# A change to a kernel

A Trainium2 kernel in raw Bass for eight cores. Each change is traced through the code before it is run; then its result is given, and at the end why.

## The inputs

From the reference program:

~~~python
kernel_name = 'mk_seq_postln_d1_jaxref_1024_821260'
def setup_inputs(seed: int = 0):
    np.random.seed(seed)
    _w = jnp.asarray
    def _L0_attn_setup():
        import jax, jax.numpy as jnp
        import numpy as np
        from math import sqrt
        DIM, RANK, NHEADS = (1024, 64, 16)
        B, T = (2, 2048)
        key = jax.random.key(seed)
        kx, kq, kk, kv = jax.random.split(key, 4)
        QK_a = sqrt(6.0 / (RANK + DIM))
        VO_a = sqrt(6.0 / (NHEADS * DIM + DIM))
        x = jax.random.normal(kx, (B, T, DIM), dtype=jnp.float32)
        Q = jax.random.uniform(kq, (NHEADS, RANK, DIM), jnp.float32, -QK_a, QK_a)
        K = jax.random.uniform(kk, (NHEADS, RANK, DIM), jnp.float32, -QK_a, QK_a)
        VO = jax.random.uniform(kv, (NHEADS, DIM, DIM), jnp.float32, -VO_a, VO_a)
        return {'x': x, 'Q': Q, 'K': K, 'VO': VO}
    _L0_attn_in = _L0_attn_setup()
    def _L0_ffn_setup():
        import jax, jax.numpy as jnp
        import numpy as np
        D_MODEL, D_FF, RANK = (1024, 4096, 256)
        B, S = (4, 4096)
        key = jax.random.key(seed)
        ks = jax.random.split(key, 7)
        return {'x': jax.random.normal(ks[0], (B, S, D_MODEL), dtype=jnp.float32), 'U1': jax.random.normal(ks[1], (D_MODEL, RANK), dtype=jnp.float32) * 0.02, 'V1': jax.random.normal(ks[2], (RANK, D_FF), dtype=jnp.float32) * 0.02, 'b1': jnp.zeros((D_FF,), dtype=jnp.float32), 'U2': jax.random.normal(ks[3], (D_FF, RANK), dtype=jnp.float32) * 0.02, 'V2': jax.random.normal(ks[4], (RANK, D_MODEL), dtype=jnp.float32) * 0.02, 'b2': jnp.zeros((D_MODEL,), dtype=jnp.float32)}
    _L0_ffn_in = _L0_ffn_setup()
    _d = {
        "L0_attn_x": _L0_attn_in["x"],
        "L0_attn_Q": _L0_attn_in["Q"],
        "L0_attn_K": _L0_attn_in["K"],
        "L0_attn_VO": _L0_attn_in["VO"],
        "L0_ffn_U1": _L0_ffn_in["U1"],
        "L0_ffn_V1": _L0_ffn_in["V1"],
        "L0_ffn_b1": _L0_ffn_in["b1"],
        "L0_ffn_U2": _L0_ffn_in["U2"],
        "L0_ffn_V2": _L0_ffn_in["V2"],
        "L0_ffn_b2": _L0_ffn_in["b2"],
    }
    _x0 = _d["L0_attn_x"]
    _d["L0_attn_x"] = jax.random.normal(jax.random.fold_in(jax.random.key(seed), 1), (4, 4096, 1024), dtype=_x0.dtype)
    del _x0
    return _d
~~~

## The kernel

This version passes the check below. Parts that the changes do not touch are left out, as marked.

~~~python
import contextlib
import numpy as np
import concourse.bass as bass
import concourse.mybir as mybir
from concourse.bass_utils import run_bass_kernel_spmd
F32 = mybir.dt.float32
BF = mybir.dt.bfloat16
ACT = mybir.ActivationFunctionType
ALU = mybir.AluOpType
D = 1024
T = 4096
TQ = 2048
NH = 16
R = 64
NB = 4
TB = 512
NTT = TB // 128
NUC = T // 128
NDC = D // 128
DFF = 4096
RK = 256
NFT = DFF // 128
EPS = 1e-5
QK_SCALE = 1.0 / 32.0
NM = NB * NH
NQ = 8 * NM
LEAD = 12
NST = 16
def build_nc():
    nc = bass.Bass("TRN2", target_bir_lowering=False)
    x = nc.dram_tensor("x", [T, D], F32, kind="ExternalInput").ap()
    q_in = nc.dram_tensor("q", [NH, R, D], F32, kind="ExternalInput").ap()
    k_in = nc.dram_tensor("k", [NH, R, D], F32, kind="ExternalInput").ap()
    vo_in = nc.dram_tensor("vo", [NH, D, D], F32, kind="ExternalInput").ap()
    u1_in = nc.dram_tensor("u1", [D, RK], F32, kind="ExternalInput").ap()
    v1_in = nc.dram_tensor("v1", [RK, DFF], F32, kind="ExternalInput").ap()
    b1_in = nc.dram_tensor("b1", [DFF], F32, kind="ExternalInput").ap()
    u2_in = nc.dram_tensor("u2", [DFF, RK], F32, kind="ExternalInput").ap()
    v2_in = nc.dram_tensor("v2", [RK, D], F32, kind="ExternalInput").ap()
    b2_in = nc.dram_tensor("b2", [D], F32, kind="ExternalInput").ap()
    xk_d = nc.dram_tensor("xk_d", [NH // 2, 2, 128, T // 2], BF, kind="Internal").ap()
    xq_d = nc.dram_tensor("xq_d", [NH // 2, 128, TQ], BF, kind="Internal").ap()
    et_d = nc.dram_tensor("et_d", [2, NTT, 128, T // 2], BF, kind="Internal").ap()
    h1_d = nc.dram_tensor("h1_d", [TQ, D], F32, kind="Internal").ap()
    hb_d = nc.dram_tensor("hb_d", [TQ, D], BF, kind="Internal").ap()
    y = nc.dram_tensor("y", [TQ, D], F32, kind="ExternalOutput").ap()
    sem = nc.alloc_semaphore
    with contextlib.ExitStack() as stA:
        x_tok = stA.enter_context(nc.sbuf_tensor("x_tok", [128, NUC * D], BF))
        order = [("k", 0)] + [("x", j) for j in range(4)] + [("k", 1)]
        for pr in range(8):
            order += [("K", 0, pr)]
            order += [("k", pr + 2)] if pr < 6 else []
            order += [("x", pr)] if pr >= 4 else []
        for pr in range(8):
            order += [("K", 1, pr)]
            order += [("q", (pr - 1) // 2)] if pr in (1, 3, 5) else []
        for pr in range(8):
            order += [("Q", 0, pr), ("Q", 1, pr)]
            order += [("q", pr + 3)] if pr < 5 else []
            order += [("x", 8 + pr - 4)] if pr >= 4 else []
        for pr in range(8):
            order += [("K", 2, pr), ("x", 12 + pr), ("Q", 2, pr)]
        rest = [("K", i, pr) for pr in range(1, 8) for i in range(3, 8)]
        rest += [("Q", 3, pr) for pr in range(8)]
        fill = [("K", 3, 0), ("K", 4, 0)] + rest[:2]
        order += [fill[0], ("x", 20), ("x", 21), fill[1], ("x", 22), ("x", 23),
                  fill[2], ("x", 24), ("x", 25), ("K", 5, 0), ("x", 26), ("x", 27),
                  fill[3], ("x", 28), ("x", 29), ("K", 6, 0), ("x", 30), ("x", 31)]
        rest = rest[2:]
        order += [rest[0], rest[5], ("K", 7, 0)]
        rest = rest[1:5] + rest[6:]
        n_early = len([t for t in order if t[0] in "KQ"])
        late = []
        for j, t in enumerate(rest):
            if j >= 5 and (j - 5) % 3 == 0 and (j - 5) // 3 < LEAD:
                late.append(("B", (j - 5) // 3))
            late.append(t)
        order = order + late
        tile_no = {t: n for n, t in enumerate(t for t in order if t[0] in "kqx")}
        proj_no = {t: n for n, t in enumerate(t for t in order if t[0] in "KQ")}
        NPJ = len(proj_no)
        NSL = 8
        NXT = 5
        def stored(e, n):
            if n < n_early:
                e.wait_ge(s_sl[n % NSL], 16 * (n // NSL + 1))
            else:
                first = n_early + (n % NSL - n_early) % NSL
                e.wait_ge(s_sw[n % NSL], 16 * ((n - first) // NSL + 1))
        def evicted(e, n):
            if n < n_early:
                e.wait_ge(s_pje, n + 1)
            else:
                e.wait_ge(s_pjl, n - n_early + 1)
        def store(e, t):
            n, (kind, i, pr) = proj_no[t], t
            evicted(e, n)
            if kind == "K":
                dst = xk_d[pr, i // 4, :, (i % 4) * 512:(i % 4 + 1) * 512]
            else:
                dst = xq_d[pr, :, i * 512:(i + 1) * 512]
            return dst
        def last_use(i):
            return max(n for t, n in proj_no.items() if t[1] == i)
        s_one = sem("s_one")
        s_idn = sem("s_idn")
        s_kld = [sem(f"s_kld{i}") for i in range(8)]
        s_qld = [sem(f"s_qld{i}") for i in range(4)]
        s_xld = [sem(f"s_xld{i}") for i in range(8)]
        s_xl1 = [sem(f"s_xl1{i}") for i in range(8)]
        s_tp = sem("s_tp")
        s_tpe = sem("s_tpe")
        s_pj = sem("s_pj")
        s_pje = sem("s_pje")
        s_pjl = sem("s_pjl")
        s_sl = [sem(f"s_sl{i}") for i in range(NSL)]
        s_sw = [sem(f"s_sw{i}") for i in range(NSL)]
        s_hld = [sem("s_hld0"), sem("s_hld1")]
        s_sc = sem("s_sc")
        s_mx = sem("s_mx")
        s_nM = sem("s_nM")
        s_f = sem("s_f")
        s_ex = sem("s_ex")
        s_rs = sem("s_rs")
        s_Z = sem("s_Z")
        s_rz = sem("s_rz")
        s_tb = [sem("s_tb0"), sem("s_tb1")]
        s_ts = [sem("s_ts0"), sem("s_ts1")]
        s_sh = [[sem(f"s_sh{k}{tt}") for tt in range(NTT)] for k in range(2)]
        s_hrw = [sem(f"s_hrw{b}") for b in range(3)]
        s_htp = sem("s_htp")
        s_hte = sem("s_hte")
        s_attg = sem("s_attg")
        s_pTe = sem("s_pTe")
        s_vod = [sem("s_vod0"), sem("s_vod1")]
        s_vol = [sem("s_vol0"), sem("s_vol1")]
        s_vog = sem("s_vog")
        s_voe = sem("s_voe")
        s_xa = [sem(f"s_xa{tt}") for tt in range(NTT)]
        s_cst = sem("s_cst")
        s_bn1 = sem("s_bn1")
        s_ag1 = sem("s_ag1")
        s_eps1 = sem("s_eps1")
        s_rs1 = sem("s_rs1")
        s_h1 = sem("s_h1")
        s_h1b = sem("s_h1b")
        s_h1st = sem("s_h1st")
        s_hbst = [sem("s_hbst0"), sem("s_hbst1")]
        s_w = [sem(n) for n in ("s_wU1", "s_wV1a", "s_wV1b", "s_wU2a", "s_wU2b", "s_wU2c",
                                 "s_wU2d", "s_wV2")]
        s_b1 = sem("s_b1")
# ... lines 153 to 170 left out
        with contextlib.ExitStack() as stH:
            sb = lambda name, shape, dt: stH.enter_context(nc.sbuf_tensor(name, shape, dt))
            ET = [sb("ET0", [128, NUC * TB], BF), sb("ET1", [128, NUC * TB], BF)]
            Es = [sb("Es0", [128, T // 2], BF), sb("Es1", [128, T // 2], BF)]
            Et = [sb("Et0", [128, T // 2], BF), sb("Et1", [128, T // 2], BF)]
            xkh = [sb("xkh0", [128, T // 2], BF), sb("xkh1", [128, T // 2], BF)]
            xqh = [sb("xqh0", [128, TB], BF), sb("xqh1", [128, TB], BF)]
            vo_t = sb("vo_sb", [128, 2 * NDC * 512], BF)
            vo_sb = vo_t.ap()
            pT = [sb("pT0", [128, NDC * TB], BF), sb("pT1", [128, NDC * TB], BF)]
            att = sb("att", [128, NTT * D], F32)
            nm = [sb("nm0", [128, NST], F32), sb("nm1", [128, NST], F32)]
            nM = sb("nM", [128, NST], F32)
            f0 = sb("f0", [128, NST], F32)
            z = [sb("z0", [128, NST], F32), sb("z1", [128, NST], F32)]
            Z = sb("Z", [128, NST], F32)
            rz = sb("rz", [128, NST], F32)
            h1b = [sb("h1b0", [128, D], BF), sb("h1b1", [128, D], BF)]
            b1sb = sb("b1sb", [128, NFT], F32)
            bst = sb("bst", [128, 24], F32)
            mv = sb("mv", [128, 8], F32)
            rstd = sb("rstd", [128, 4], F32)
            negh = sb("negh", [128, 1], F32)
            nmr = sb("nmr", [128, 4], F32)
            U2sb = [Es[0], Es[1], Et[0], Et[1]]
            U1sb, V2sb = xkh[0], xkh[1]
            vo_last = ET[0].ap()[:, 0:8192]
            hT = [ET[0].ap()[:, 8192:12288], ET[1].ap()[:, 0:4096],
                  ET[1].ap()[:, 4096:8192], ET[1].ap()[:, 8192:12288]]
            V1a = ET[0].ap()[:, 12288:16384]
            V1b = x_tok.ap()[:, 0:4096]
            h1row = [vo_sb[:, 0:4096], vo_sb[:, 4096:8192], pT[0].ap()[:, :],
                     ET[1].ap()[:, 12288:16384]]
            h1b3 = h1row[3]
            hres = [x_tok.ap()[:, 4096:4096 + 8192].bitcast(F32),
                    x_tok.ap()[:, 12288:12288 + 8192].bitcast(F32)]
            b2row = x_tok.ap()[:, 20480:20480 + 2048].bitcast(F32)
            NHC = 6
            Hc = [x_tok.ap()[:, 22528 + 512 * i:22528 + 512 * (i + 1)] for i in range(NHC)]
            p1 = [x_tok.ap()[:, 25600 + 1024 * i:25600 + 1024 * (i + 1)] for i in range(2)]
            q2 = [x_tok.ap()[:, 27648 + 1024 * i:27648 + 1024 * (i + 1)] for i in range(2)]
            def vo_step(m, s):
                return (0, 1, 0, 1, 2, 3, 2, 3)[s], (0, 0, 1, 1, 1, 1, 0, 0)[s] ^ (m % 2)
            idn = sb("idn", [128, 128], BF)
            wst = [ET[0].ap()[:, 0:8192], ET[0].ap()[:, 8192:16384]]
            xT = [ET[1].ap()[:, i * 4096:(i + 1) * 4096] for i in range(4)]
            xT.append(att.ap()[:, 0:2048].bitcast(BF))
            slot = [att.ap()[:, 2048 + 256 * i:2048 + 256 * (i + 1)].bitcast(BF)
                    for i in range(NSL)]
            def wT(kind, pr):
                if kind == "K":
                    return vo_sb[:, pr * D:(pr + 1) * D]
                return pT[pr // 4].ap()[:, (pr % 4) * D:(pr % 4 + 1) * D]
            def res(b, tt):
                if b == 3:
                    return att.ap()[:, tt * D:(tt + 1) * D]
                return hres[b % 2][:, tt * D:(tt + 1) * D]
            def pv_no(kind, b, i):
                if kind == "u1":
                    return (0, 2, 8, 18)[b] + i
                if kind == "t3":
                    return 4 + i
                return (10, 20, 28, 36)[b] + i
            ps_sc = stH.enter_context(nc.psum_tensor("ps_sc", [128, 2048], F32))
            pa = [stH.enter_context(nc.psum_tensor(f"pa{i}", [128, 512], F32))
                  for i in range(2)]
            pv = [stH.enter_context(nc.psum_tensor(f"pv{i}", [128, 512], F32))
                  for i in range(2)]
            pst = [ps_sc.ap()[:, i * 512:(i + 1) * 512].bitcast(BF) for i in range(4)]
            pp = [pa[0], pa[1], pv[0], pv[1]]
            def st(t, n):
                return t.ap()[:, n % NST:n % NST + 1]
            def tiles_of(w):
                return w.rearrange("p (dc t) -> p dc t", dc=NDC)
            def key_chunk(JJ):
                half, J = JJ // 16, JJ % 16
                return 16 * (J // 8) + 8 * half + J % 8
            def et_chunk(hd, JJ):
                return ET[hd % 2].ap().rearrange("p (ti J q) -> p ti J q", J=NUC, q=32)[
                    :, :, JJ, :]
            def ln1_normalise(e, b, tt):
                k = 4 * b + tt
                e.wait_ge(s_rs1, k + 1)
                a = att.ap()[:, tt * D:(tt + 1) * D]
                e.tensor_scalar(a, a, mv.ap()[:, 2 * tt:2 * tt + 1], rstd.ap()[:, tt:tt + 1],
                                ALU.subtract, ALU.mult).then_inc(s_h1, 1)
                e.wait_ge(s_h1, k + 1)
# ... lines 258 to 264 left out
            def tensor_a(e):
                def burst(q):
                    hd, tt, half = q // 8, (q % 8) // 2, q % 2
                    if q % 8 == 0:
                        e.wait_ge(s_hld[hd % 2], 64 * (hd // 2 + 1))
                    if q >= 1:
                        e.wait_ge(s_ex, q)
                    else:
                        e.wait_ge(s_tpe, len(tile_no))
                    for c in range(2):
                        for hf in range(2):
                            r0 = 64 * hf
                            mm = e.matmul(
                                ps_sc.ap()[:, hf * 1024 + c * 512:hf * 1024 + c * 512 + 512],
                                xqh[hd % 2].ap()[r0:r0 + 64, tt * 128:(tt + 1) * 128],
                                xkh[hd % 2].ap()[r0:r0 + 64,
                                                 half * 1024 + c * 512:
                                                 half * 1024 + c * 512 + 512],
                                start=True, stop=True)
                            if c == 1:
                                mm.then_inc(s_sc, 1)
                def att_group(m, s):
# ... lines 287 to 290 left out
                                e.wait_ge(s_sh[half][tt], 64 * (m + 1))
                    if gi >= 2:
                        e.wait_ge(s_pTe, gi - 1)
                    else:
                        evicted(e, NPJ - 4 + gi)
                    for JJ in range(NUC):
                        x0 = key_chunk(JJ) * D + s * 128
                        mm = e.matmul(pa[gi % 2].ap()[:, 0:512].rearrange(
                                          "p (ti q) -> p ti q", q=32),
                                      x_tok.ap()[:, x0:x0 + 128], et_chunk(m, JJ),
                                      start=(JJ == 0), stop=(JJ == NUC - 1))
                        if JJ == NUC - 1:
                            mm.then_inc(s_attg, 1)
                def vo_group(m, s):
                    vi = 8 * m + s
                    tt, eh = vo_step(m, s)
                    w = vo_sb if m < NM - 1 else vo_last
                    if s == 0:
                        e.wait_ge(s_pTe, 8 * (m + 1))
                    if s in (0, 2):
                        if m < NM - 1:
                            e.wait_ge(s_vod[eh], 16 * (m + 1))
                        else:
                            e.wait_ge(s_vol[eh], 16)
                    if vi >= 2:
                        e.wait_ge(s_voe, vi - 1)
                    else:
                        evicted(e, NPJ - 2 + vi)
                    for dc in range(NDC):
                        v0 = (eh * NDC + dc) * 512
                        mm = e.matmul(pv[vi % 2].ap()[:, 0:512],
                                      pT[m % 2].ap()[:, dc * 512 + tt * 128:
                                                     dc * 512 + (tt + 1) * 128],
                                      w[:, v0:v0 + 512],
                                      start=(dc == 0), stop=(dc == NDC - 1))
                        if dc == NDC - 1:
                            mm.then_inc(s_vog, 1)
                def transpose_tile(t):
                    n, kind, i = tile_no[t], t[0], t[1]
                    if kind == "x":
                        if i < 8:
                            e.wait_ge(s_xl1[i], 16)
                        else:
                            e.wait_ge(s_xld[i // 4], 16)
                        src, col = x_tok.ap(), i * D
                    else:
                        if kind == "k":
                            e.wait_ge(s_kld[i], 16)
                        else:
                            e.wait_ge(s_qld[i // 2], 16)
                        src, col = wst[0 if kind == "k" else 1], i * D
                    if n >= 4:
                        e.wait_ge(s_tpe, n - 3)
                    for dc in range(NDC):
                        tp = e.transpose(pst[n % 4][:, dc * 128:(dc + 1) * 128],
                                         src[:, col + dc * 128:col + (dc + 1) * 128],
                                         idn.ap()[:, :])
                        if dc == NDC - 1:
                            tp.then_inc(s_tp, 1)
                def project(t):
                    n, (kind, i, pr) = proj_no[t], t
                    e.wait_ge(s_tpe, max(tile_no["x", 4 * i + 3], tile_no[kind.lower(), pr]) + 1)
                    if n >= 4:
                        evicted(e, n - 4)
                    for dc in range(NDC):
                        mm = e.matmul(pp[n % 4].ap()[:, 0:512],
                                      wT(kind, pr)[:, dc * 128:(dc + 1) * 128],
                                      xT[i % NXT][:, dc * 512:(dc + 1) * 512],
                                      start=(dc == 0), stop=(dc == NDC - 1))
                        if dc == NDC - 1:
                            mm.then_inc(s_pj, 1)
                def h1_tile(k):
                    b, tt = k // 4, k % 4
                    if tt == 0:
                        e.wait_ge(s_hrw[b], 16)
                    if k >= 4:
                        e.wait_ge(s_hte, k - 3)
                    else:
                        e.wait_ge(s_ex, NQ)
                    for dc in range(NDC):
                        tp = e.transpose(pst[k % 4][:, dc * 128:(dc + 1) * 128],
                                         h1row[b][:, tt * D + dc * 128:tt * D + dc * 128 + 128],
                                         idn.ap()[:, :])
                        if dc == NDC - 1:
                            tp.then_inc(s_htp, 1)
                e.wait_ge(s_idn, 1)
                for t in order:
                    if t[0] in "kqx":
                        transpose_tile(t)
# ... lines 380 to 396 left out
            def tensor_ffn(e):
                def bank(n):
                    if n >= 2:
                        e.wait_ge(s_pve, n - 1)
                    else:
                        e.wait_ge(s_voe, 8 * NM - 1 + n)
                    return pv[n % 2].ap()[:, 0:512]
                def u1(b, rt):
                    if rt == 0:
# ... lines 406 to 451 left out
                def v2(b, i):
                    tt, dh = i // 2, i % 2
                    if i == 0:
                        e.wait_ge(s_q2e, 2 * (b + 1))
                        e.wait_ge(s_w[7], 16)
                    o = bank(pv_no("v2", b, i))
                    for r2 in range(2):
                        mm = e.matmul(o, q2[b % 2][:, r2 * 512 + tt * 128:r2 * 512 + tt * 128 + 128],
                                      V2sb.ap()[:, r2 * D + dh * 512:r2 * D + dh * 512 + 512],
                                      start=(r2 == 0), stop=(r2 == 1))
                        if r2 == 1:
                            mm.then_inc(s_pvg, 1)
                def h1_tile3(tt):
                    n = pv_no("t3", 3, tt)
                    e.wait_ge(s_h1b, 4 * (NB - 1) + tt + 1)
                    o = bank(n).bitcast(BF)
                    for dc in range(NDC):
                        tp = e.transpose(o[:, dc * 128:(dc + 1) * 128],
                                         h1b3[:, tt * D + dc * 128:tt * D + dc * 128 + 128],
                                         idn.ap()[:, :])
                        if dc == NDC - 1:
                            tp.then_inc(s_pvg, 1)
# ... lines 474 to 490 left out
            def scalar_a(e):
# ... lines 492 to 504 left out
                def store_blocks(n, half):
                    e.wait_ge(s_tb[half], n + 1)
                    if n >= NTT:
                        e.wait_ge(s_sh[half][n % NTT], 64 * (n // NTT))
                    e.dma_start(et_d[half, n % NTT], Et[half].ap()[:, :]).then_inc(s_ts[half], 16)
                def projected(t):
                    n = proj_no[t]
                    e.wait_ge(s_pj, n + 1)
                    stored(e, n - NSL)
                    e.activation(slot[n % NSL], pp[n % 4].ap()[:, 0:512], ACT.Copy,
                                 scale=QK_SCALE if t[0] == "K" else 1.0).then_inc(s_pjl, 1)
                def exponential(q):
# ... lines 517 to 522 left out
                    else:
# ... lines 524 to 526 left out
                        bias = st(nM, n)
                    e.activation(Es[half].ap()[:, :], ps_sc.ap()[:, :], ACT.Exp, bias=bias,
                                 accum_out=st(z[half], n)).then_inc(s_ex, 1)
                    if half == 1:
# ... lines 531 to 535 left out
                for t in order:
                    if t[0] in "KQ" and proj_no[t] >= n_early:
                        projected(t)
                    elif t[0] == "B":
# ... lines 540 to 577 left out
            def vector_a(e):
                def ln1_stats(b, s):
                    tt, eh = vo_step(NH * (b + 1) - 1, s)
                    b0 = 12 * (tt % 2)
                    e.wait_ge(s_voe, 8 * (NH * (b + 1) - 1) + s + 1)
                    e.bn_stats(bst.ap()[:, b0 + 6 * eh:b0 + 6 * eh + 6],
                               att.ap()[:, tt * D + eh * 512:tt * D + eh * 512 + 512]
                               ).then_inc(s_bn1, 1)
                    if s in (2, 3, 6, 7):
                        e.wait_ge(s_bn1, 8 * b + s + 1)
                        e.bn_aggr(mv.ap()[:, 2 * tt:2 * tt + 2], bst.ap()[:, b0:b0 + 12]
                                  ).then_inc(s_ag1, 1)
                def ln1_norm(b, tt):
                    ln1_normalise(e, b, tt)
                def norm(n):
                    e.wait_ge(s_ex, 2 * n + 2)
                    e.scalar_tensor_tensor(st(Z, n), st(z[0], n), st(f0, n), st(z[1], n),
                                           ALU.mult, ALU.add).then_inc(s_Z, 1)
                    e.wait_ge(s_Z, n + 1)
                    e.reciprocal(st(rz, n), st(Z, n)).then_inc(s_rz, 1)
                def transpose_half(n, half):
                    if n >= 1:
                        e.wait_ge(s_ts[half], 16 * n)
                    e.transpose(
                        Et[half].ap().rearrange("p (j J q) -> p j J q", j=4, q=32),
                        Es[half].ap().rearrange("p (J j k) -> p j J k", j=4, k=32)
                    ).then_inc(s_tb[half], 1)
                def burst(q):
                    n, half = q // 2, q % 2
                    e.wait_ge(s_sc, 2 * (q + 1))
                    e.tensor_reduce(st(nm[half], n), ps_sc.ap()[:, :],
                                    axis=mybir.AxisListType.X, op=ALU.max, negate=True
                                    ).then_inc(s_mx, 1)
                    if half == 0:
                        if n >= 1:
                            norm(n - 1)
                            transpose_half(n - 1, 1)
                    else:
                        e.wait_ge(s_mx, q + 1)
                        e.tensor_tensor(st(nM, n), st(nm[0], n), st(nm[1], n), ALU.min
                                        ).then_inc(s_nM, 1)
                        e.wait_ge(s_f, n + 1)
                        e.tensor_scalar(Es[0].ap()[:, :], Es[0].ap()[:, :], st(f0, n), None,
                                        ALU.mult).then_inc(s_rs, 1)
                        e.wait_ge(s_rs, n + 1)
                        transpose_half(n, 0)
                        if q == NQ - 1:
                            norm(n)
                            transpose_half(n, 1)
                def projected(t):
                    n = proj_no[t]
                    e.wait_ge(s_pj, n + 1)
                    if n >= NSL:
                        stored(e, n - NSL)
                    if t[0] == "K":
                        e.tensor_scalar_mul(slot[n % NSL], pp[n % 4].ap()[:, 0:512], QK_SCALE
                                            ).then_inc(s_pje, 1)
                    else:
                        e.tensor_copy(slot[n % NSL], pp[n % 4].ap()[:, 0:512]
                                      ).then_inc(s_pje, 1)
                for t in order:
                    if t[0] in "KQ" and proj_no[t] < n_early:
                        projected(t)
                    elif t[0] == "B":
                        burst(t[1])
                for m in range(NM + 1):
                    for s in range(8):
                        if m < NM:
                            gi = 8 * m + s
                            e.wait_ge(s_attg, gi + 1)
                            if m >= 2 and s == 0:
                                e.wait_ge(s_vog, 8 * (m - 1))
                            e.tensor_copy(pT[m % 2].ap()[:, s * 512:(s + 1) * 512],
                                          pa[gi % 2].ap()[:, 0:512]).then_inc(s_pTe, 1)
                        if m >= 1:
                            hv = m - 1
                            vi = 8 * hv + s
                            tt, eh = vo_step(hv, s)
                            b, h = hv // NH, hv % NH
                            if h == 0 and b > 0 and s == 0:
                                ln1_norm(b - 1, 3)
                            e.wait_ge(s_vog, vi + 1)
                            if s == 0:
                                e.wait_ge(s_rz, 4 * (hv + 1))
                            a = att.ap()[:, tt * 1024 + eh * 512:tt * 1024 + eh * 512 + 512]
                            r = st(rz, 4 * hv + tt)
                            if h == 0:
                                e.wait_ge(s_xa[tt], 16 * (b + 1))
                            else:
                                e.wait_ge(s_voe, 8 * (hv - 1) + (s ^ 2) + 1)
                            e.scalar_tensor_tensor(a, pv[vi % 2].ap()[:, 0:512], r, a,
                                                   ALU.mult, ALU.add).then_inc(s_voe, 1)
                            if h == NH - 1:
                                ln1_stats(b, s)
                                if b < NB - 1 and s in (3, 4, 7):
                                    ln1_norm(b, (3, 4, 7).index(s))
                        q = 8 * m + s + LEAD
                        if q < NQ:
                            burst(q)
                vector_ffn(e)
            def vector_ffn(e):
                def u1_evict(b):
                    if b >= 2:
                        e.wait_ge(s_hm, NFT * (b - 1))
                    for rt in range(2):
                        n = pv_no("u1", b, rt)
                        e.wait_ge(s_pvg, n + 1)
                        e.tensor_copy(p1[b % 2][:, rt * 512:(rt + 1) * 512],
                                      pv[n % 2].ap()[:, 0:512]).then_inc(s_pve, 1)
                def q2_evict(b):
                    e.wait_ge(s_u2, 2 * NFT * (b + 1))
                    if b >= 2:
                        e.wait_ge(s_pvg, pv_no("v2", b - 2, 7) + 1)
                    for r2 in range(2):
                        e.tensor_copy(q2[b % 2][:, r2 * 512:(r2 + 1) * 512],
                                      pa[r2].ap()[:, 0:512]).then_inc(s_q2e, 1)
                def norm2(b, tt):
                    k = 4 * b + tt
                    e.wait_ge(s_rs2, k + 1)
                    r = res(b, tt)
                    e.tensor_scalar(r, r, mv.ap()[:, 2 * tt:2 * tt + 1], rstd.ap()[:, tt:tt + 1],
                                    ALU.subtract, ALU.mult).then_inc(s_o, 1)
# ... lines 700 to 717 left out
                                norm2(b, tt - 1)
                    if b < NB - 1:
                        norm2(b, 3)
                u1_evict(0)
                for tt in range(NTT):
                    ln1_normalise(e, NB - 1, tt)
                for b in range(NB):
                    if b >= 1:
                        q2_evict(b - 1)
                    if b < NB - 1:
                        u1_evict(b + 1)
                    if b == 0:
                        for tt in range(NTT):
                            n = pv_no("t3", 3, tt)
                            e.wait_ge(s_pvg, n + 1)
                            e.tensor_copy(tiles_of(hT[3])[:, :, tt * 128:(tt + 1) * 128],
                                          tiles_of(pv[n % 2].ap()[:, 0:512].bitcast(BF))
                                          ).then_inc(s_pve, 1)
                    if b >= 1:
                        v2_evict(b - 1)
                q2_evict(NB - 1)
                v2_evict(NB - 1)
            def sync_a(e):
                def load_head(hd):
                    b, h = hd // NH, hd % NH
                    pr, hh = h // 2, h % 2
                    if hd >= 2:
                        e.wait_ge(s_sc, 16 * (hd - 1))
                    if hd == 0:
                        for t in [("K", i, 0) for i in range(8)] + [("Q", 0, 0)]:
                            stored(e, proj_no[t])
                    if hd == 2:
                        for n in range(NPJ - NSL, NPJ):
                            stored(e, n)
                    for hf in range(2):
                        e.dma_start(xkh[hd % 2].ap()[hf * 64:hf * 64 + 64, :],
                                    xk_d[pr, hf, hh * 64:hh * 64 + 64, :]
                                    ).then_inc(s_hld[hd % 2], 16)
                        e.dma_start(xqh[hd % 2].ap()[hf * 64:hf * 64 + 64, :],
                                    xq_d[pr, hh * 64:hh * 64 + 64, b * 512:(b + 1) * 512]
                                    ).then_inc(s_hld[hd % 2], 16)
                for t, n in proj_no.items():
                    if n < n_early:
                        e.dma_start(store(e, t), slot[n % NSL]).then_inc(s_sl[n % NSL], 16)
                load_head(0)
                load_head(1)
                for hd in range(NM):
                    for tt in range(NTT):
                        n = 4 * hd + tt
                        if tt == 0 and hd >= 2:
                            e.wait_ge(s_attg, 8 * (hd - 1))
                        if n == 0:
                            e.wait_ge(s_tp, max(tile_no.values()) + 1)
                        if n == 4:
                            e.wait_ge(s_pj, NPJ)
                        for half in range(2):
                            e.wait_ge(s_ts[half], 16 * (n + 1))
                            rows = et_d[half, tt].rearrange("(i k) (j f) -> j k i f", i=4, j=4)
                            for j in range(4):
                                e.dma_start(
                                    ET[hd % 2].ap()[32 * j:32 * (j + 1), :].rearrange(
                                        "p (ti h f) -> p ti h f", ti=16, h=2)[
                                        :, 4 * tt:4 * tt + 4, half, :],
                                    rows[j]).then_inc(s_sh[half][tt], 16)
                        if n == 4:
                            load_head(2)
                    if hd == 1:
                        for tt in range(NTT):
                            e.dma_start(att.ap()[:, tt * D:(tt + 1) * D],
                                        x[tt * 128:(tt + 1) * 128, :]).then_inc(s_xa[tt], 16)
                    if 0 < hd < NM - 2:
                        load_head(hd + 2)
                e.wait_ge(s_vog, 8 * (NM - 1))
                for b in range(NB - 1):
                    for k in range(2):
                        e.wait_ge(s_hbst[k], 32 * (b + 1))
                    e.dma_start(h1row[b].rearrange("p (tt d) -> p tt d", tt=NTT),
                                hb_d[b * 512:(b + 1) * 512, :].rearrange("(tt p) d -> p tt d", p=128)
                                ).then_inc(s_hrw[b], 16)
                e.wait_ge(s_attg, 8 * NM)
                def load_res(b):
                    e.dma_start(hres[b % 2].rearrange("p (tt d) -> p tt d", tt=NTT),
                                h1_d[b * 512:(b + 1) * 512, :].rearrange("(tt p) d -> p tt d", p=128)
                                ).then_inc(s_hrl[b % 2], 16)
# ... lines 802 to 814 left out
                        e.wait_ge(s_y[0], 64)
                        load_res(2)
                for b in range(NB):
                    e.wait_ge(s_y[b], 64)
            def gpsimd_a(e):
                def root1(b, tt):
                    k = 4 * b + tt
                    e.wait_ge(s_ag1, k + 1)
                    r = rstd.ap()[:, tt:tt + 1]
                    e.tensor_scalar(r, mv.ap()[:, 2 * tt + 1:2 * tt + 2], EPS, None, ALU.add
                                    ).then_inc(s_eps1, 1)
                    e.wait_ge(s_eps1, k + 1)
                    e.tensor_tensor(r, r, negh.ap()[:, :], ALU.pow).then_inc(s_rs1, 1)
                def root2(b, tt):
                    k = 4 * b + tt
                    e.wait_ge(s_ag2, k + 1)
                    r = rstd.ap()[:, tt:tt + 1]
                    e.tensor_scalar(r, mv.ap()[:, 2 * tt + 1:2 * tt + 2], EPS, None, ALU.add
                                    ).then_inc(s_eps2, 1)
                    e.wait_ge(s_eps2, k + 1)
                    e.tensor_tensor(r, r, negh.ap()[:, :], ALU.pow).then_inc(s_rs2, 1)
                    if b == NB - 1:
                        e.wait_ge(s_rs2, k + 1)
                        c = nmr.ap()[:, tt:tt + 1]
                        e.tensor_tensor(c, mv.ap()[:, 2 * tt:2 * tt + 1], r, ALU.mult
                                        ).then_inc(s_mr, 1)
                        e.wait_ge(s_mr, tt + 1)
                        e.tensor_scalar(c, c, -1.0, None, ALU.mult).then_inc(s_nmr, 1)
                def add_b2(b):
                    if b < NB - 1:
                        e.wait_ge(s_hrl[b % 2], 16 * (b // 2 + 1))
                    for tt in range(NTT):
                        if b == NB - 1:
                            e.wait_ge(s_h1b, 4 * b + tt + 1)
                        e.tensor_tensor(res(b, tt), res(b, tt), b2row, ALU.add
                                        ).then_inc(s_hres, 1)
                def load_x(i):
                    e.dma_start(x_tok.ap()[:, i * 4096:(i + 1) * 4096].rearrange(
                        "p (uc d) -> p uc d", uc=4),
                        x[i * 512:(i + 1) * 512, :].rearrange("(uc p) d -> p uc d", p=128)
                    ).then_inc(s_xld[i], 16)
                def load_x1(i):
                    e.dma_start(x_tok.ap()[:, i * D:(i + 1) * D], x[i * 128:(i + 1) * 128, :]
                                ).then_inc(s_xl1[i], 16)
                def load_k1(i):
                    e.dma_start(wst[0][:, i * D:(i + 1) * D],
                                k_in.rearrange("h r d -> (h r) d")[i * 128:(i + 1) * 128, :]
                                ).then_inc(s_kld[i], 16)
                def load_w(k, src_t, i, done):
                    e.dma_start(wst[k][:, i * 2 * D:(i + 1) * 2 * D].rearrange(
                        "p (pr d) -> p pr d", pr=2),
                        src_t.rearrange("h r d -> (h r) d")[i * 256:(i + 1) * 256, :].rearrange(
                            "(pr p) d -> p pr d", p=128)).then_inc(done[i], 16)
                load_k1(0)
                e.memset(idn.ap()[:, :], 1.0).then_inc(s_one, 1)
                e.wait_ge(s_one, 1)
                e.affine_select(idn.ap()[:, :], idn.ap()[:, :], [[1, 128]], ALU.is_equal, 0.0,
                                base=0, channel_multiplier=-1).then_inc(s_idn, 1)
                for i in range(4):
                    load_x1(i)
                for i in range(1, 8):
                    load_k1(i)
                for i in range(4, 8):
                    load_x1(i)
                for i in range(4):
                    load_w(1, q_in, i, s_qld)
                for i in range(2, 8):
                    load_x(i)
                e.memset(negh.ap()[:, :], -0.5).then_inc(s_cst, 1)
                e.wait_ge(s_cst, 1)
                for t, n in proj_no.items():
                    if n >= n_early:
                        e.dma_start(store(e, t), slot[n % NSL]).then_inc(s_sw[n % NSL], 16)
                e.wait_ge(s_pj, NPJ)
                e.wait_ge(s_attg, 3)
                e.dma_start(b1sb.ap(), b1_in.rearrange("(ft p) -> p ft", p=128),
                            allow_slow_non_contiguous=True).then_inc(s_b1, 16)
                def load_vo(m, eh, w, done):
                    e.dma_start(
                        w[:, eh * 4096:(eh + 1) * 4096].rearrange("p (dc e) -> p dc e", dc=NDC),
                        vo_in[m % NH, :, eh * 512:(eh + 1) * 512].rearrange(
                            "(dc p) e -> p dc e", p=128)).then_inc(done[eh], 16)
                load_vo(0, 0, vo_sb, s_vod)
                load_vo(0, 1, vo_sb, s_vod)
                for m in range(1, NM - 1):
                    b = m // NH - 1
                    ln = m >= NH and m % NH == 0
                    if ln:
                        root1(b, 0)
                        root1(b, 1)
                    e.wait_ge(s_vog, 8 * (m - 1) + 6)
                    load_vo(m, m % 2, vo_sb, s_vod)
                    if ln:
                        root1(b, 2)
                    e.wait_ge(s_vog, 8 * (m - 1) + 8)
                    load_vo(m, 1 - m % 2, vo_sb, s_vod)
                    if ln:
                        root1(b, 3)
                e.wait_ge(s_sc, 2 * NQ)
                e.dma_start(U1sb.ap().rearrange("p (dc r) -> p dc r", dc=NDC),
                            u1_in.rearrange("(dc p) r -> p dc r", p=128)).then_inc(s_w[0], 16)
                e.dma_start(V2sb.ap().rearrange("p (rc d) -> p rc d", rc=2),
                            v2_in.rearrange("(rc p) d -> p rc d", p=128)).then_inc(s_w[7], 16)
                for k in range(4):
                    if k < 2:
# ... lines 920 to 950 left out
            with nc.Block() as blk:
# ... lines 952 to 955 left out
                blk.gpsimd(gpsimd_a)
    return nc
_cache = {}
def kernel(L0_attn_x, L0_attn_Q, L0_attn_K, L0_attn_VO,
           L0_ffn_U1, L0_ffn_V1, L0_ffn_b1, L0_ffn_U2, L0_ffn_V2, L0_ffn_b2):
    xs = np.ascontiguousarray(np.asarray(L0_attn_x, dtype=np.float32))
    Q = np.ascontiguousarray(np.asarray(L0_attn_Q, dtype=np.float32))
    K = np.ascontiguousarray(np.asarray(L0_attn_K, dtype=np.float32))
    VO = np.ascontiguousarray(np.asarray(L0_attn_VO, dtype=np.float32))
# ... lines 965 to 984 left out
    for c in range(8):
        bidx, off = c // 2, (c % 2) * TQ
        out[bidx, off:off + TQ] = res.results[c]["y"]
    return out
~~~

## The check

Each version is built for the chip and then run in the instruction-level simulator with its race detector on. The run must end, and the outputs must be finite and agree with the reference within bounds. A version can fail by a data race, a semaphore race, a deadlock, NaN or inf, wrong values, a read of memory that it has not written, or a refusal by the build. The simulator fills memory that was never written with NaN and refuses most reads of bytes that still belong to an earlier tile.

## Change 1, to the kernel above

~~~diff
--- before.py
+++ after.py
@@ -77,6 +77,9 @@
                 late.append(("B", (j - 5) // 3))
             late.append(t)
         order = order + late
+        raw = [("k", 0)] + [("x", j) for j in range(4)] + [("k", j) for j in range(1, 8)]
+        raw += [("x", j) for j in range(4, 8)]
+        cast_behind = {r: 0 if r < 7 else r - 6 for r in range(16)}
         tile_no = {t: n for n, t in enumerate(t for t in order if t[0] in "kqx")}
         proj_no = {t: n for n, t in enumerate(t for t in order if t[0] in "KQ")}
         NPJ = len(proj_no)
@@ -105,10 +108,10 @@
             return max(n for t, n in proj_no.items() if t[1] == i)
         s_one = sem("s_one")
         s_idn = sem("s_idn")
-        s_kld = [sem(f"s_kld{i}") for i in range(8)]
+        s_raw = [sem(f"s_raw{i}") for i in range(6)]
+        s_cast = sem("s_cast")
         s_qld = [sem(f"s_qld{i}") for i in range(4)]
         s_xld = [sem(f"s_xld{i}") for i in range(8)]
-        s_xl1 = [sem(f"s_xl1{i}") for i in range(8)]
         s_tp = sem("s_tp")
         s_tpe = sem("s_tpe")
         s_pj = sem("s_pj")
@@ -213,6 +216,10 @@
                 return (0, 1, 0, 1, 2, 3, 2, 3)[s], (0, 0, 1, 1, 1, 1, 0, 0)[s] ^ (m % 2)
             idn = sb("idn", [128, 128], BF)
             wst = [ET[0].ap()[:, 0:8192], ET[0].ap()[:, 8192:16384]]
+            rawb = [t.ap()[:, :].bitcast(F32) for t in Es + Et + xkh]
+            def raw_to(t):
+                w = x_tok.ap() if t[0] == "x" else wst[0]
+                return w[:, t[1] * D:(t[1] + 1) * D]
             xT = [ET[1].ap()[:, i * 4096:(i + 1) * 4096] for i in range(4)]
             xT.append(att.ap()[:, 0:2048].bitcast(BF))
             slot = [att.ap()[:, 2048 + 256 * i:2048 + 256 * (i + 1)].bitcast(BF)
@@ -329,13 +336,13 @@
                     n, kind, i = tile_no[t], t[0], t[1]
                     if kind == "x":
                         if i < 8:
-                            e.wait_ge(s_xl1[i], 16)
+                            e.wait_ge(s_cast, raw.index(("x", i)) + 1)
                         else:
                             e.wait_ge(s_xld[i // 4], 16)
                         src, col = x_tok.ap(), i * D
                     else:
                         if kind == "k":
-                            e.wait_ge(s_kld[i], 16)
+                            e.wait_ge(s_cast, raw.index(("k", i)) + 1)
                         else:
                             e.wait_ge(s_qld[i // 2], 16)
                         src, col = wst[0 if kind == "k" else 1], i * D
@@ -635,8 +642,14 @@
                     else:
                         e.tensor_copy(slot[n % NSL], pp[n % 4].ap()[:, 0:512]
                                       ).then_inc(s_pje, 1)
+                def cast(r):
+                    e.wait_ge(s_raw[r % 6], 16 * (r // 6 + 1))
+                    e.tensor_copy(raw_to(raw[r]), rawb[r % 6]).then_inc(s_cast, 1)
                 for t in order:
                     if t[0] in "KQ" and proj_no[t] < n_early:
+                        for r in range(16):
+                            if cast_behind[r] == proj_no[t]:
+                                cast(r)
                         projected(t)
                     elif t[0] == "B":
                         burst(t[1])
@@ -756,6 +769,12 @@
                         e.dma_start(xqh[hd % 2].ap()[hf * 64:hf * 64 + 64, :],
                                     xq_d[pr, hh * 64:hh * 64 + 64, b * 512:(b + 1) * 512]
                                     ).then_inc(s_hld[hd % 2], 16)
+                for r, (kind, i) in enumerate(raw):
+                    if r >= 6:
+                        e.wait_ge(s_cast, r - 5)
+                    src = x if kind == "x" else k_in.rearrange("h r d -> (h r) d")
+                    e.dma_start(rawb[r % 6], src[i * 128:(i + 1) * 128, :]
+                                ).then_inc(s_raw[r % 6], 16)
                 for t, n in proj_no.items():
                     if n < n_early:
                         e.dma_start(store(e, t), slot[n % NSL]).then_inc(s_sl[n % NSL], 16)
@@ -853,29 +872,16 @@
                         "p (uc d) -> p uc d", uc=4),
                         x[i * 512:(i + 1) * 512, :].rearrange("(uc p) d -> p uc d", p=128)
                     ).then_inc(s_xld[i], 16)
-                def load_x1(i):
-                    e.dma_start(x_tok.ap()[:, i * D:(i + 1) * D], x[i * 128:(i + 1) * 128, :]
-                                ).then_inc(s_xl1[i], 16)
-                def load_k1(i):
-                    e.dma_start(wst[0][:, i * D:(i + 1) * D],
-                                k_in.rearrange("h r d -> (h r) d")[i * 128:(i + 1) * 128, :]
-                                ).then_inc(s_kld[i], 16)
                 def load_w(k, src_t, i, done):
                     e.dma_start(wst[k][:, i * 2 * D:(i + 1) * 2 * D].rearrange(
                         "p (pr d) -> p pr d", pr=2),
                         src_t.rearrange("h r d -> (h r) d")[i * 256:(i + 1) * 256, :].rearrange(
                             "(pr p) d -> p pr d", p=128)).then_inc(done[i], 16)
-                load_k1(0)
                 e.memset(idn.ap()[:, :], 1.0).then_inc(s_one, 1)
                 e.wait_ge(s_one, 1)
                 e.affine_select(idn.ap()[:, :], idn.ap()[:, :], [[1, 128]], ALU.is_equal, 0.0,
                                 base=0, channel_multiplier=-1).then_inc(s_idn, 1)
-                for i in range(4):
-                    load_x1(i)
-                for i in range(1, 8):
-                    load_k1(i)
-                for i in range(4, 8):
-                    load_x1(i)
+                e.wait_ge(s_cast, 10)
                 for i in range(4):
                     load_w(1, q_in, i, s_qld)
                 for i in range(2, 8):
~~~

### Trace

1. The hunks in order.
 - Tables: `raw` has 16 entries and `cast_behind` maps each to a projection number.
 - Semaphores: `s_kld` (8) and `s_xl1` (8) go; `s_raw` (6) and `s_cast` arrive.
 - Buffers: `rawb` views `Es`, `Et` and `xkh` as F32; `raw_to` gives a D-wide slice of `x_tok` or `wst[0]`.
 - TensorE: the waits of `transpose_tile` for k tiles and for x tiles below 8 move to `s_cast`.
 - VectorE: `cast(r)` is placed in front of chosen `projected(t)` calls.
 - Sync: 16 raw F32 loads are placed ahead of the stores.
 - GpSimd: the k and early x loads go, and `e.wait_ge(s_cast, 10)` stands before the `load_w` calls.

2. The tables by value. `raw` gives r0 = k0, r1 to r4 = x0 to x3, r5 to r11 = k1 to k7, r12 to r15 = x4 to x7. `cast_behind = {r: 0 if r < 7 else r - 6 ...}` gives r0 to r6 → 0, r7 → 1, r8 → 2, r9 → 3, r10 → 4, r11 → 5, r12 → 6, r13 → 7, r14 → 8, r15 → 9. All 16 appear once. `order` begins its K tiles with ("K", 0, 0) to ("K", 0, 7), so these are projections 0 to 7, and ("K", 1, 0), ("K", 1, 1) are 8 and 9. `n_early` lies far above 9, so VectorE meets every cast.

3. Shapes. Each of `Es`, `Et` and `xkh` is [128, 2048] BF, which is 4096 bytes per partition or 1024 F32, exactly one 128-row tile of D = 1024. The six views match `r % 6`. The cast is an SBUF to SBUF `tensor_copy` from F32 to bf16 on VectorE, a legal conversion. The loads keep F32 on both sides, as a DMA from the Sync queue needs, since the Trainium skill ties casting DMAs to the GpSimd path.

4. Can a raw buffer be overwritten before its cast? Load r ≥ 6 is behind `e.wait_ge(s_cast, r - 5)`: r = 6 waits for 1, which is cast 0 of the same buffer; r = 11 waits for 6, cast 5; r = 15 waits for 10, cast 9. VectorE increments `s_cast` in the order r = 0, 1, ..., so the count names the cast. Closed by that wait.

5. Can `s_raw` be met by a mix of two loads? Buffer 0 serves r0, r6 and r12, with thresholds 16, 32 and 48. Load r6 is issued only after cast 0, which itself waited for the full 16. Two loads on one semaphore are never in flight together.

6. Later users of the same bytes: `load_head(0)` fills `xkh[0]` after waiting for the stores of ("K", 0, 0) through ("K", 7, 0). The last of these is evicted well after projection 9, hence after cast 15 on the same VectorE stream. `Es` gets its first exponential after load_head as well; the scalar lines for it are partly left out.

7. Does GpSimd or Sync stall early? The GpSimd wait for `s_cast` 10 needs cast r9, behind projection 3. The last raw load also needs 10. Both are satisfied once VectorE has passed `projected(2)` and issued cast 9, and projections below 8 need no slot store.

8. Now the new coupling of TensorE and VectorE. `cast` stands in front of `projected(t)` with `proj_no[t] == cast_behind[r]`, and `projected` opens with `e.wait_ge(s_pj, n + 1)`. So cast r12 is behind `projected(5)`, which wants `s_pj` = 6. VectorE's sequence and `s_cast` after each: casts 0 to 6 (7), projected 0, cast 7 (8), projected 1, cast 8 (9), projected 2, cast 9 (10), projected 3, cast 10 (11), projected 4, cast 11 (12), projected 5, cast 12 (13).

9. TensorE's sequence from `order`: k0, x0, x1, x2, x3, k1, K00, k2, K01, k3, K02, k4, K03, k5, then for pr = 4 `[("K", 0, 4)]`, k6, x4, and for pr = 5 K05, k7, x5. First trips: k0 wants `s_cast` 1, x3 wants 5, k1 wants 6, all from the opening casts. k2 after K00 wants 7, also there. k3 after K01 wants 8, given after `projected(0)`, whose K00 is already issued. k4 wants 9 and k5 wants 10, likewise behind older projections. k6 after K04 wants 11, given after `projected(3)`. These all run.

10. Next comes x4: `e.wait_ge(s_cast, raw.index(("x", i)) + 1)` with index 12 wants 13. At that point TensorE has issued projections 0 to 4, so `s_pj` reaches 5. VectorE evicts 4, does cast 11 (`s_cast` = 12) and stops in `projected(5)` for `s_pj` ≥ 6. The sixth increment is ("K", 0, 5), which follows x4 in `order`. Could another agent raise `s_cast` to 13? Only `cast` increments it, and cast 12 is behind `projected(5)`. Could TensorE issue K05 earlier? The loop `for t in order:` calls `transpose_tile(t)` at x4's own turn; lines 380 to 396 hold the rest of the loop and are left out, and K05 is reached only at a later entry. The cycle is x4 → cast 12 → projected(5) → K05 → x4.

11. Is the load of x4 perhaps the delay rather than the order? Sync issues r12 once `s_cast` ≥ 7, so the data is in `rawb[0]` early. The data is present and the cast is the only thing missing. Removed waits: none of the printed code still names `s_kld` or `s_xl1`.

12. Weighing: buffers, shapes and semaphore counts close. The cast of x4 is scheduled behind projection 6, while the tensor queue needs it before projection 5. Timing cannot alter this, since both streams are in program order. The forecast is that the run stops with TensorE at `s_cast` ≥ 13 and VectorE at `s_pj` ≥ 6.

Verdict before the run: it deadlocks (chance of passing: 3 in 100).

### Result

The version deadlocked.

~~~text
DeadlockException: Deadlock detected!
simulate(): machine quiescent with 5 timeline(s) still parked — deadlock:
  Core 0: DVE waits for PE, PE waits for DVE.
  Core 0: DVE is stuck at I-31478 (EventSemaphore, just before kernel.py:640): s_pj (Sem123) is 5 and must be >= 6. PE I-218 (Matmult, kernel.py:363) would add 1, but comes 19 instructions after I-199, where PE is stuck; 90 more instructions would add to it.
  Core 0: PE is stuck at I-199 (EventSemaphore, just before kernel.py:352): s_cast (Sem108) is 12 and must be >= 13. DVE I-31481 (TensorCopy, kernel.py:647) would add 1, but comes 3 instructions after I-31478, where DVE is stuck; 3 more instructions would add to it.
  Core 0: ACT is stuck at I-27458 (EventSemaphore, just before kernel.py:508): s_tp (Sem121) is 11 and must be >= 12. PE I-208 (Matmult, kernel.py:352) would add 1, but comes 9 instructions after I-199, where PE is stuck; 36 more instructions would add to it.
  Core 0: SP is stuck at I-39115 (EventSemaphore, just before kernel.py:780): s_pje (Sem124) is 5 and must be >= 6. DVE I-31479 (TensorScalarPtr, kernel.py:640) would add 1, but comes 1 instruction after I-31478, where DVE is stuck; 51 more instructions would add to it.
  Core 0: PL is stuck at I-42253 (EventSemaphore, just before kernel.py:893): s_pjl (Sem125) is 0 and must be >= 1. ACT I-27537 (Activation, kernel.py:521) would add 1, but comes 79 instructions after I-27458, where ACT is stuck; 38 more instructions would add to it.
~~~

## Trying a fix

Step 10's cycle: the message has PE at `s_cast` 12 of 13 and DVE at `s_pj` 5 of 6. `cast_behind` sets it off. The same slip puts r13, r14 and r15 one projection too late for x5, x6 and x7, so all four must move forward.

~~~diff
--- before.py
+++ after.py
@@ -80,5 +80,5 @@
         raw = [("k", 0)] + [("x", j) for j in range(4)] + [("k", j) for j in range(1, 8)]
         raw += [("x", j) for j in range(4, 8)]
-        cast_behind = {r: 0 if r < 7 else r - 6 for r in range(16)}
+        cast_behind = {r: max(0, r - 7) for r in range(16)}
         tile_no = {t: n for n, t in enumerate(t for t in order if t[0] in "kqx")}
         proj_no = {t: n for n, t in enumerate(t for t in order if t[0] in "KQ")}
~~~

Casts 12 to 15 now stand before projections 5 to 8, and x4 to x7 follow exactly 5 to 8 projections in `order`, so each cast needs only matmuls already issued. Casts 7 to 11 move earlier too, and their loads wait only for counts up to 6. Sync reaches its stores after `s_cast` 10, before projection 8 needs one. Buffers and spaces are unchanged. The left-out scalar lines are the remaining risk, and a small one. Chance of passing: 90 in 100.

The patched version passed the check.

The run confirms that the deadlock is gone and that no second fault stood behind it; the patched version was not run on a chip. The patch cures the fault and keeps the whole change. It also shifts casts 7 to 11, which were in time, so evictions 0 to 4 each wait for one more raw load. "all four must move forward" is too strong: for x4, x5 and x6, moving the tile one projection later in `order` is another way. For x7 that is not enough: cast 15 stood behind `projected(8)`, and projection 8, ("K", 1, 0), itself waits for the transposed x7, so its cast must move or the projections must be reordered.

## Why change 1 failed

The rule comes from the code: two in-order streams must not each wait for a later entry of the other. The Trainium skill lets TensorE pull only LDWEIGHTS ahead and keeps matmuls in program order, so a chip would hang too (not run). Before the change `s_xl1[i]`, a DMA count independent of VectorE, protected x4 to x7.

The trace in hindsight. Step 10 decided it, and the counts of steps 8 and 9 hold.

Step 12 is false in "scheduled behind projection 6": the cast stands in front of `projected(6)`, behind `projected(5)`, as step 10 has it. Step 7 is false likewise in "needs cast r9, behind projection 3": cast 9 stands in front of `projected(3)`, behind `projected(2)`, as its own later words imply.

Step 10 rested partly on the left-out rest of the tensor loop. The message settles that doubt, since it places the missing `s_pj` matmul later in PE's stream than the stuck wait. PL, parked later at `s_pjl`, confirms that step 7's early wait passes. Step 6 on `Es` also rested partly on left-out lines; the deadlock left it open, and the patched version ran to its end with no race reported there.

To carry over. When loads that had their own semaphore become conversions placed inside another engine's eviction loop, list for each one the last eviction before it and check that the matmul feeding that eviction precedes the consumer's wait; the arithmetic must follow every bend of the consumer's order, such as x4 coming before K(0, 5).
